# A change to a kernel

A Trainium2 kernel in raw Bass. Each change is traced through the code before it is run; then its result is given, and at the end why.

## The inputs

The reference program's inputs, by name, type and shape:

~~~text
x: float32 [8, 256, 256]
ctx_1024: float32 [8, 120, 256]
L0_attn_Wq: float32 [256, 1024]
L0_attn_Wk: float32 [256, 1024]
L0_attn_Wv: float32 [256, 1024]
L0_attn_Wo: float32 [1024, 256]
L0_attn_bo: float32 [256]
L0_xattn_Wq: float32 [256, 256]
L0_xattn_Wk: float32 [256, 256]
L0_xattn_Wv: float32 [256, 256]
L0_xattn_gru_wih: float32 [768, 256]
L0_xattn_gru_whh: float32 [768, 256]
L0_xattn_gru_bih: float32 [768]
L0_xattn_gru_bhh: float32 [768]
L0_xattn_slot_norm_w: float32 [256]
L0_xattn_input_norm_w: float32 [256]
L0_ffn_gate_w: float32 [256, 8]
L0_ffn_gate_b: float32 [8]
L0_ffn_sh_w1: float32 [256, 1024]
L0_ffn_sh_b1: float32 [1024]
L0_ffn_sh_w2: float32 [1024, 256]
L0_ffn_sh_b2: float32 [256]
L0_ffn_ew1: float32 [8, 256, 1024]
L0_ffn_eb1: float32 [8, 1024]
L0_ffn_ew2: float32 [8, 1024, 256]
L0_ffn_eb2: float32 [8, 256]
~~~

## The kernel

This version passes the check below. Parts that the changes do not touch are left out, as marked.

~~~python
from contextlib import ExitStack
import concourse.bass as bass
from concourse import mybir
F32 = mybir.dt.float32
F16 = mybir.dt.float16
BF16 = mybir.dt.bfloat16
U32 = mybir.dt.uint32
ALU = mybir.AluOpType
ACT = mybir.ActivationFunctionType
AX = mybir.AxisListType.X
ds = bass.ds
P = 128
WS = 64.0
LN_EPS = 1e-5
RMS_EPS = 1e-6
SUM_EPS = 1e-6
TOP_EPS = 1e-9
class Stage:
    def __init__(self, nc, ctx, name, steps=("done",), unit=1, ahead=1):
        self.sem = ctx.enter_context(nc.semaphore(name))
        self.steps, self.unit, self.ahead = list(steps), unit, ahead
        if ahead:
            nc.gpsimd.sem_inc(self.sem, unit * len(self.steps) * ahead)
    def did(self, step, instruction):
        assert step in self.steps
        instruction.then_inc(self.sem, self.unit)
    def at(self, item, step=None):
        i = len(self.steps) - 1 if step is None else self.steps.index(step)
        return item * (self.unit * len(self.steps)) + self.unit * (len(self.steps) * self.ahead + i + 1)
def need(engine, stage, item, step=None):
    value = stage.at(item, step)
    if isinstance(value, int) and value <= 0:
        return
    engine.wait_ge(stage.sem, value)
def settle(engine, spare):
    engine.sem_inc(spare, 1)
def three_passes(pe, out, pairs, **kw):
    products = [(w[i], a[j]) for w, a in pairs for i, j in ((0, 0), (0, 1), (1, 0))]
    for n, (w, a) in enumerate(products):
        last = pe.matmul(out, w, a, start=n == 0, stop=n == len(products) - 1, **kw)
    return last
def decoder_layer(nc, a, out):
    PE, SC, VE, PO, SY = nc.tensor, nc.scalar, nc.vector, nc.gpsimd, nc.sync
    NB, S, D = a["x"].shape
    M = a["ctx_1024"].shape[1]
    INNER = a["L0_attn_Wq"].shape[1]
    HD = 64
    E, _, I = a["L0_ffn_ew1"].shape
    T = NB * S
    NT, DC, IC = T // P, D // P, I // P
    PAIRS = INNER // P
    G3 = 3 * D
    GT = 512
    NG = T // GT
    BG = GT // S
    ITERS = 3
    TG = GT // P
    NTILE = 2 * T // P + E - 1
    SCALE = float(HD) ** -0.5
    XSCALE = float(D) ** -0.5
    top = ExitStack()
    with top:
        def sb(ctx, name, shape, dt=F32):
            return ctx.enter_context(nc.sbuf_tensor(name, shape, dt))
        ps = top.enter_context(nc.psum_tensor("ps", [P, 8, 512], F32))
        def stage(ctx, name, *steps, unit=1, ahead=1):
            return Stage(nc, ctx, name, steps or ("done",), unit, ahead)
        spare = {e: top.enter_context(nc.semaphore(f"spare_{k}")) for e, k in ((SC, "sc"), (VE, "ve"))}
        ident = sb(top, "ident", [P, P])
# ... lines 70 to 73 left out
        powh = sb(top, "powh", [P, 8])
        iota = sb(top, "iota", [P, E])
        iotai = sb(top, "iotai", [P, E], mybir.dt.int32)
        xs = sb(top, "xs", [P, NT, D])
# ... lines 78 to 82 left out
        rows_x = nc.dram_tensor("rows_x", [NTILE * P, D], F32, kind="Internal").ap()
        rows_y = nc.dram_tensor("rows_y", [NTILE * P, D], F32, kind="Internal").ap()
# ... lines 85 to 102 left out
        SY.dma_start(rows_x.rearrange("(t p) d -> p t d", p=P),
                     zrow[:, :].unsqueeze(1).broadcast_to((P, NTILE, D))).then_inc(zeroed.sem, 16)
        need(VE, const, 0)
        constv.did("mask", VE.tensor_copy(mask[:, :], maskf[:, :]))
        constv.did("identb", VE.tensor_copy(identb[:, :], ident[:, :]))
        constv.did("iota", VE.tensor_copy(iota[:, :], iotai[:, :]))
        def cut(v, hi, lo, src, chain, names, scale=WS):
            chain.did(names[0], v.tensor_scalar(hi, src, scale, None, ALU.mult))
            return chain, names[1], (lambda: v.scalar_tensor_tensor(lo, src, scale, hi, ALU.mult, ALU.subtract))
        with ExitStack() as c:
# ... lines 113 to 120 left out
            prob = sb(c, "prob", [P, 2, 384])
# ... lines 122 to 124 left out
            nmx = sb(c, "nmx", [P, 2, 2])
            den = sb(c, "den", [P, 2, 2])
# ... lines 127 to 141 left out
            nc.all_engine_barrier()
            SY.dma_start(xs[:, :, :], a["x"].rearrange("b (t p) d -> p (b t) d", p=P)).then_inc(ld_xs.sem, 16)
            bo_row = a["L0_attn_bo"].rearrange("(o d) -> o d", o=1)
            SY.dma_start(bo[:, :], bo_row.broadcast_to((P, D))).then_inc(ld_bo.sem, 16)
            zero.did("qpad", VE.memset(qpad[:, :, :], 0.0))
            srcs = [a[f"L0_attn_W{k}"].rearrange("(c p) n -> p c n", p=P) for k in "qkv"]
            srcs.append(a["L0_attn_Wo"].rearrange("(s p) n -> p s n", p=P))
            for n, src in enumerate(srcs):
                need(SC, w_cut, n - 2)
                st = wst[n % 2]
                dst = st[:, :, :] if n < 3 else st[:, :, :].rearrange("p c n -> p (c n)").rearrange(
                    "p (s n) -> p s n", s=PAIRS)
                SC.dma_start(dst, src).then_inc(ld_w[n % 2].sem, 16)
            for n in range(4):
                need(VE, ld_w[n % 2], n // 2)
# ... lines 157 to 162 left out
                w_cut.did("hi", VE.tensor_scalar(hi, src, WS, None, ALU.mult))
                need(VE, w_cut, n, "hi")
                w_cut.did("lo", VE.scalar_tensor_tensor(lo, src, WS, hi, ALU.mult, ALU.subtract))
            need(PO, ld_xs, 0)
            need(PO, ld_bo, 0)
            bo_add.did("done", PO.tensor_tensor(
                xs[:, :, :], xs[:, :, :], bo[:, :].unsqueeze(1).broadcast_to((P, NT, D)), ALU.add))
            need(PE, const, 0, "ident")
            xv = a["x"].rearrange("b (t p) d -> b p t d", p=P)
            with nc.Fori(0, NB // 2) as i:
                for u in range(2):
                    b = i * 2 + u
                    need(SY, x_tr, b - 2)
                    SY.dma_start(xin[u][:, :, :], xv[b]).then_inc(ld_x[u].sem, 16)
                    need(PE, ld_x[u], i)
                    need(PE, x_lo, b - 2)
# ... lines 179 to 188 left out
                    x_lo.did("done", VE.tensor_tensor(xT[1][:, :, ds(b * S, S)], pv,
                                                      xT[0][:, :, ds(b * S, S)], ALU.subtract))
# ... lines 191 to 221 left out
            def project_out(n):
                need(SC, qk_mm, n)
                need(SC, s_mm, n - 1)
                qkv_ev.did("k", SC.mul(kT[:, :], ps[:, 0, S:2 * S], 1 / WS))
                for h in range(2):
                    r = slice(HD * h, HD * h + HD)
                    qkv_ev.did(f"q{h}", SC.mul(qpad[r, h, :], ps[r, 0, 0:S], 1 / WS))
            def values_out(n, u):
                need(VE, v_mm, n)
                need(VE, o_mm, n - 2)
                v_ev.did("done", VE.tensor_scalar(v_sb[u][:, :, :], ps[:, 1, 0:S].rearrange("p (t n) -> p t n", n=P),
                                                  1 / WS, None, ALU.mult))
            def scores(m, u):
                need(PE, qkv_ev, m)
                need(PE, expo, m - 2)
                bank = (2, 6)[u]
                for h in range(2):
                    for t in range(2):
                        o = ps[:, bank + h, 0:P] if t == 0 else ps[:, bank + h, P:3 * P]
                        PE.matmul(o, qpad[:, h, t * P:t * P + P], kT[:, 0:(t + 1) * P], start=True, stop=False)
                        mm = PE.matmul(ps[:, bank + h, 2 * P * t:2 * P * t + P], identb[:, :], mask[:, :],
                                       start=False, stop=True)
                s_mm.did("done", mm)
            def maxima(m, u):
                sv = ps[:, 2:4, :] if u == 0 else ps[:, 6:8, :]
                need(VE, s_mm, m)
                need(VE, expo, m - 1)
                smax.did("q0", VE.tensor_reduce(mx[:, :, 0:1], sv[:, :, 0:P], AX, ALU.max))
                smax.did("q1", VE.tensor_reduce(mx[:, :, 1:2], sv[:, :, P:3 * P], AX, ALU.max))
                need(VE, smax, m, "q1")
                smax.did("neg", VE.tensor_scalar(nmx[:, :, :], mx[:, :, :], -SCALE, None, ALU.mult))
            def exponentials(m, u, h):
                sv = ps[:, 2:4, :] if u == 0 else ps[:, 6:8, :]
                if h == 0:
                    need(SC, smax, m)
                    need(SC, pt_mm, m - 1)
                    need(SC, norm, m - 1)
                if True:
                    for t in range(2):
                        r = slice(0, P) if t == 0 else slice(P, 3 * P)
                        expo.did(f"h{h}q{t}", SC.activation(prob[:, h, r], sv[:, h, r], ACT.Exp,
                                                            bias=nmx[:, h, t:t + 1], scale=SCALE,
                                                            accum_out=den[:, h, t:t + 1]))
            def normalise(m):
                need(VE, expo, m)
                norm.did("recip", VE.reciprocal(rden[:, :, :], den[:, :, :]))
                need(VE, norm, m, "recip")
                for h in range(2):
                    for t in range(2):
                        r = slice(0, P) if t == 0 else slice(P, 3 * P)
                        norm.did(f"h{h}q{t}", VE.tensor_scalar(prob[:, h, r], prob[:, h, r], rden[:, h, t:t + 1],
                                                               None, ALU.mult))
            def transpose_prob(m):
                need(PE, norm, m)
                need(PE, pt_ev, m - 1)
                need(PE, o_ev, m - 1)
                for h in range(2):
                    for blk in range(3):
                        mm = PE.transpose(ps[:, 4 + h, blk * P:blk * P + P], prob[:, h, blk * P:blk * P + P],
                                          ident[:, :])
                pt_mm.did("done", mm)
                need(VE, pt_mm, m)
                need(VE, o_mm, m - 1)
                pt_ev.did("done", VE.tensor_copy(pT[:, :, :], ps[:, 4:6, 0:384]))
            def weigh_values(m, u, slot, batch):
# ... lines 287 to 289 left out
                for t, key, cols_ in ((0, 0, 0), (1, 0, P), (1, 1, 2 * P)):
                    for h in range(2):
                        r = slice(HD * h, HD * h + HD)
                        mm = PE.matmul(ps[r, 4 + t, 384:512], v_sb[u][:, key, r], pT[:, h, cols_:cols_ + P],
                                       start=key == 0, stop=key == t, skip_group_check=True)
                o_mm.did("done", mm)
                need(VE, o_mm, m)
                need(VE, y_mm, batch - 1)
                hi, lo = (o[:, slot, :].rearrange("p (t q) -> p t q", t=2) for o in oT)
                o_ev.did("hi", VE.tensor_copy(hi, ps[:, 4:6, 384:512]))
                need(VE, o_ev, m, "hi")
                o_ev.did("lo", VE.tensor_tensor(lo, ps[:, 4:6, 384:512], hi, ALU.subtract))
            def output_projection(b, last_item, projected):
                need(PE, o_ev, last_item)
# ... lines 304 to 314 left out
                ln.did("add", VE.scalar_tensor_tensor(y, ps[:, 0, :].rearrange("p (t n) -> p t n", n=D), 1 / WS, y,
                                                      ALU.mult, ALU.add))
# ... lines 317 to 325 left out
                ln.did("eps", VE.tensor_scalar(ve[:, :].unsqueeze(2), mv[:, :, 1:2], LN_EPS, None, ALU.add))
                need(PO, ln, b, "eps")
                ln_pow.did("done", PO.tensor_tensor(rstd[:, :], ve[:, :], powh[:, 0:2], ALU.pow))
                need(VE, ln_pow, b)
                for t in range(2):
                    ln.did(f"out{t}", VE.tensor_scalar(tile[t], tile[t], mv[:, t, 0:1], rstd[:, t:t + 1],
                                                       ALU.subtract, ALU.mult))
            def step(n, u, b, p, qkv=True, mid=True, pv=True, pv_slot=None, pv_batch=None, y_read=-1):
                if mid:
                    scores(n - 1, 1 - u)
# ... lines 336 to 357 left out
            def inner(b):
                with nc.Fori(1, PAIRS // 2) as k:
                    for u in range(2):
                        step(b * PAIRS + k * 2 + u, u, b, k * 2 + u, pv_slot=k * 2 + (u - 2), pv_batch=b, y_read=b - 1)
            step(0, 0, 0, 0, mid=False, pv=False)
            step(1, 1, 0, 1, pv=False)
            inner(0)
            with nc.Fori(1, NB) as b:
                for u in range(2):
                    step(b * PAIRS + u, u, b, u, pv_slot=PAIRS - 2 + u, pv_batch=b - 1, y_read=b - 2)
                output_projection(b - 1, b * PAIRS - 1, b * PAIRS + 1)
                inner(b)
            N = NB * PAIRS
            step(N, 0, None, None, qkv=False, pv_slot=PAIRS - 2, pv_batch=NB - 1)
            step(N + 1, 1, None, None, qkv=False, mid=False, pv_slot=PAIRS - 1, pv_batch=NB - 1)
            output_projection(NB - 1, N - 1, N - 1)
            nc.all_engine_barrier()
        slots = sb(mid, "slots", [P, DC, T])
        with ExitStack() as c:
            whh = [sb(c, f"whh{i}", [P, DC, G3], F16) for i in range(2)]
            vw = [sb(c, f"vw{i}", [P, NB, G3], F16) for i in range(2)]
            kq = [sb(c, f"kq{i}", [P, DC, NB * M], F16) for i in range(2)]
            b_tz = sb(c, "b_tz", [P, 6])
            bih = sb(c, "bih", [P, 6])
            bhh = sb(c, "bhh", [P, 6])
            with ExitStack() as q:
                wk, wq, wv = (sb(q, f"x_{k}", [P, DC, D]) for k in ("wk", "wq", "wv"))
                wn = [sb(q, f"gw{i}", [P, G3 // P, D]) for i in range(2)]
                wihT = sb(q, "wihT", [P, DC, G3])
                whhT = sb(q, "whhT", [P, DC, G3])
                wa = sb(q, "wa", [P, DC, D])
                wb = sb(q, "wb", [P, DC, G3])
                ctxt = sb(q, "ctxt", [P, NB, D])
                pnT = sb(q, "pnT", [P, DC, NB * M])
                kqf = sb(q, "kqf", [P, NB * M])
                vwf = sb(q, "vwf", [P, G3])
                sqc = sb(q, "sqc", [P, D])
                ssc = sb(q, "ssc", [P, NB])
                rc = sb(q, "rc", [P, NB])
                nw = sb(q, "nw", [P, 2, DC])
                snw = sb(q, "snw", [P, DC])
                ld = stage(q, "x_ld", unit=16)
                line = stage(q, "x_line")
                nc.all_engine_barrier()
                loads = [
                    (wk[:, :, :], a["L0_xattn_Wk"].rearrange("(c p) n -> p c n", p=P)),
                    (wq[:, :, :], a["L0_xattn_Wq"].rearrange("(c p) n -> p c n", p=P)),
                    (wv[:, :, :], a["L0_xattn_Wv"].rearrange("(c p) n -> p c n", p=P)),
                    (wn[0][:, :, :], a["L0_xattn_gru_wih"].rearrange("(c p) n -> p c n", p=P)),
                    (wn[1][:, :, :], a["L0_xattn_gru_whh"].rearrange("(c p) n -> p c n", p=P)),
                    (ctxt[0:M, :, :], a["ctx_1024"].rearrange("b m d -> m b d")),
                    (bih[:, :], a["L0_xattn_gru_bih"].rearrange("(c p) -> p c", p=P)),
                    (bhh[:, :], a["L0_xattn_gru_bhh"].rearrange("(c p) -> p c", p=P)),
                    (nw[:, 0, :], a["L0_xattn_input_norm_w"].rearrange("(c p) -> p c", p=P)),
                    (nw[:, 1, :], a["L0_xattn_slot_norm_w"].rearrange("(c p) -> p c", p=P)),
                ]
                for n, (dst, src) in enumerate(loads):
                    SY.dma_start(dst, src, allow_slow_non_contiguous=n >= 6).then_inc(ld.sem, 16)
                for eng in (PE, SC, VE):
                    need(eng, ld, len(loads) - 1)
                count = [0]
                def after(engine):
                    need(engine, line, count[0] - 1)
                def made(ins):
                    line.did("done", ins)
                    count[0] += 1
                def run(engine, make):
                    after(engine)
                    made(make())
                run(VE, lambda: VE.tensor_tensor(b_tz[:, :], bih[:, :], bhh[:, :], ALU.add))
                run(VE, lambda: VE.tensor_scalar(b_tz[:, :], b_tz[:, :], 0.5, None, ALU.mult))
                run(VE, lambda: VE.tensor_scalar(bhh[:, :], bhh[:, :], 0.5, None, ALU.mult))
                run(VE, lambda: VE.tensor_scalar(snw[:, :], nw[:, 1, :], XSCALE * WS, None, ALU.mult))
                for b in range(NB):
                    run(SC, lambda: SC.activation(sqc[0:M, :], ctxt[0:M, b, :], ACT.Square,
                                                  accum_out=ssc[0:M, b:b + 1]))
                run(VE, lambda: VE.tensor_scalar(ssc[0:M, :], ssc[0:M, :], 1.0 / D, RMS_EPS, ALU.mult, ALU.add))
                run(PO, lambda: PO.tensor_tensor(rc[0:M, :], ssc[0:M, :], powh[0:M, 0:NB], ALU.pow))
                run(VE, lambda: VE.tensor_tensor(ctxt[0:M, :, :], ctxt[0:M, :, :],
                                                 rc[0:M, :].unsqueeze(2).broadcast_to((M, NB, D)), ALU.mult))
                for ch in range(DC):
                    after(PE)
                    for b in range(NB):
                        tr = PE.transpose(ps[:, b // 4, (b % 4) * M:(b % 4) * M + M],
                                          ctxt[0:M, b, ch * P:ch * P + P], ident[0:M, 0:M])
                    made(tr)
                    run(VE, lambda: VE.tensor_scalar(
                        pnT[:, ch, :].rearrange("p (k m) -> p k m", k=2), ps[:, 0:2, 0:4 * M], nw[:, 0, ch:ch + 1],
                        None, ALU.mult))
                    for w, wt in ((wn[0], wihT), (wn[1], whhT)):
                        after(PE)
                        for g in range(G3 // P):
                            tr = PE.transpose(ps[:, g // 3, (g % 3) * P:(g % 3) * P + P],
                                              w[:, g, ch * P:ch * P + P], ident[:, :])
                        made(tr)
                        run(VE, lambda: VE.tensor_copy(wt[:, ch, :].rearrange("p (k m) -> p k m", k=2),
                                                       ps[:, 0:2, 0:3 * P]))
                run(VE, lambda: VE.tensor_scalar(whh[0][:, :, :], whhT[:, :, :], WS, None, ALU.mult))
                run(VE, lambda: VE.scalar_tensor_tensor(whh[1][:, :, :], whhT[:, :, :], WS, whh[0][:, :, :],
                                                        ALU.mult, ALU.subtract))
                for e in range(DC):
                    after(PE)
                    for f in range(DC):
                        PE.matmul(ps[:, 0, 0:D], wk[:, f, e * P:e * P + P], wq[:, f, :], start=f == 0,
                                  stop=f == DC - 1)
                    for k in range(2):
                        for f in range(DC):
                            mm = PE.matmul(ps[:, 1 + k, 0:3 * P], wv[:, f, e * P:e * P + P],
                                           wihT[:, f, k * 3 * P:(k + 1) * 3 * P], start=f == 0, stop=f == DC - 1)
                    made(mm)
                    run(VE, lambda: VE.tensor_copy(wa[:, e, :], ps[:, 0, 0:D]))
                    run(VE, lambda: VE.tensor_copy(wb[:, e, :].rearrange("p (k m) -> p k m", k=2),
                                                   ps[:, 1:3, 0:3 * P]))
                half = NB * M // 2
                for d in range(DC):
                    after(PE)
                    for k in range(2):
                        for e in range(DC):
                            mm = PE.matmul(ps[:, k, 0:half], wa[:, e, d * P:d * P + P],
                                           pnT[:, e, k * half:(k + 1) * half], start=e == 0, stop=e == DC - 1)
                    made(mm)
                    run(VE, lambda: VE.tensor_scalar(kqf[:, :].rearrange("p (k m) -> p k m", k=2), ps[:, 0:2, 0:half],
                                                     snw[:, d:d + 1], None, ALU.mult))
                    run(VE, lambda: VE.tensor_copy(kq[0][:, d, :], kqf[:, :]))
                    run(VE, lambda: VE.tensor_tensor(kq[1][:, d, :], kqf[:, :], kq[0][:, d, :], ALU.subtract))
                for b in range(NB):
                    after(PE)
                    for k in range(2):
                        for e in range(DC):
                            mm = PE.matmul(ps[0:M, k, 0:3 * P], pnT[:, e, b * M:(b + 1) * M],
                                           wb[:, e, k * 3 * P:(k + 1) * 3 * P], start=e == 0, stop=e == DC - 1)
                    made(mm)
                    run(VE, lambda: VE.tensor_scalar(vwf[0:M, :].rearrange("p (k m) -> p k m", k=2),
                                                     ps[0:M, 0:2, 0:3 * P], WS, None, ALU.mult))
                    run(VE, lambda: VE.tensor_copy(vw[0][0:M, b, :], vwf[0:M, :]))
                    run(VE, lambda: VE.tensor_tensor(vw[1][0:M, b, :], vwf[0:M, :], vw[0][0:M, b, :], ALU.subtract))
                for t in range(NT):
                    after(PE)
                    for ch in range(DC):
                        tr = PE.transpose(ps[:, 0, ch * P:ch * P + P], xs[:, t, ch * P:ch * P + P], ident[:, :])
                    made(tr)
                    run(VE, lambda: VE.tensor_copy(slots[:, :, t * P:t * P + P],
                                                   ps[:, 0, 0:2 * P].rearrange("p (c t) -> p c t", c=DC)))
                nc.all_engine_barrier()
            sh = [[sb(c, f"s{i}{g}", [P, DC, GT], F16) for i in range(2)] for g in range(NG)]
            sq = sb(c, "sq", [P, DC, GT])
            diag = [sb(c, f"diag{i}", [P, TG, P]) for i in range(2)]
            rr = [sb(c, f"rr{i}", [P, GT]) for i in range(2)]
            sc = sb(c, "sc", [P, BG, S])
            ex = sb(c, "ex", [P, BG, S])
            an = sb(c, "an", [P, GT])
            anh = [[sb(c, f"an{i}{u}", [P, GT], F16) for i in range(2)] for u in range(2)]
            msq = sb(c, "msq", [P, TG])
            rms = sb(c, "rms", [P, TG])
            gmx = sb(c, "gmx", [P, BG])
            gneg = sb(c, "gneg", [P, BG])
            gden = sb(c, "gden", [P, BG])
            grec = sb(c, "grec", [P, BG])
            cse = sb(c, "cse", [P, TG])
            crec = sb(c, "crec", [P, TG])
            tr_, tz, hn, t1, t2, nn, dl = (sb(c, k, [P, GT]) for k in ("tr_", "tz", "hn", "t1", "t2", "nn", "dl"))
            R_sc = stage(c, "R_sc", "hi", "sq", "rr", ahead=2)
            R_ve = stage(c, "R_ve", "lo", "msq", "diag", "sc", ahead=2)
            R_po = stage(c, "R_po", ahead=2)
            R_pe = stage(c, "R_pe", "ss", "rb", "sc", ahead=2)
            A_sc = stage(c, "A_sc", "e0", "e1", "rr", "hi", ahead=2)
            A_ve = stage(c, "A_ve", "mx", "neg", "recip", "m0", "m1", "cse", "crec", "diag", "an", "lo", ahead=2)
            A_pe = stage(c, "A_pe", "cs", "rb", ahead=2)
            G_pe = stage(c, "G_pe", "r", "z", "hn", "xn", ahead=2 * NG)
            G_sc = stage(c, "G_sc", "tr", "tz", "hn", "nn", ahead=2)
            G_ve = stage(c, "G_ve", "t1", "t2", "u", "out", ahead=2 * NG)
            G_po = stage(c, "G_po", ahead=2)
            nc.all_engine_barrier()
            def along_free(dst, values):
                return VE.tensor_tensor(dst[:, :, :], ident[:, :].unsqueeze(1).broadcast_to((P, TG, P)),
                                        values[:, :].unsqueeze(2).broadcast_to((P, TG, P)), ALU.mult)
            def first_of_tiles(bank):
                return ps[:, bank, :].rearrange("p (t n) -> p t n", n=P)[:, :, 0:1]
            def r_parts(n, g):
                hi, lo = sh[g]
                src = slots[:, :, g * GT:(g + 1) * GT]
                need(SC, G_ve, 2 * (n - NG) + 1)
                need(SC, G_pe, 2 * (n - NG) + 1)
                R_sc.did("hi", SC.copy(hi[:, :, :], src))
                need(SC, R_pe, n - 1, "ss")
                R_sc.did("sq", SC.activation(sq[:, :, :], src, ACT.Square))
                need(VE, R_sc, n, "hi")
                R_ve.did("lo", VE.tensor_tensor(lo[:, :, :], src, hi[:, :, :], ALU.subtract))
            def r_norm(n, g):
                need(PE, R_sc, n, "sq")
# ... lines 548 to 559 left out
                R_po.did("done", PO.tensor_tensor(rms[:, :], msq[:, :], powh[:, 0:TG], ALU.pow))
# ... lines 561 to 585 left out
            def a_softmax(n):
# ... lines 587 to 599 left out
                for k in range(BG):
                    A_ve.did(f"m{k}", VE.tensor_scalar(ex[0:M, k, :], ex[0:M, k, :], grec[0:M, k:k + 1], None,
                                                       ALU.mult))
            def a_sums(n, r_behind=True):
                need(PE, A_ve, n, "m1")
                if r_behind:
# ... lines 606 to 616 left out
                A_ve.did("diag", along_free(diag[1], crec))
            def a_weights(n, u, r_behind=True):
                need(PE, A_ve, n, "diag")
                if r_behind:
# ... lines 621 to 633 left out
                A_ve.did("lo", VE.tensor_tensor(anh[u][1][0:M, :], an[0:M, :], anh[u][0][0:M, :], ALU.subtract))
# ... lines 635 to 678 left out
            def gru_out(n, u, g, ch):
# ... lines 680 to 686 left out
                G_po.did("done", PO.tensor_tensor(dl[:, :], h, nn[:, :], ALU.subtract))
# ... lines 688 to 690 left out
                G_ve.did("out", VE.scalar_tensor_tensor(h, dl[:, :], 0.5, nn[:, :], ALU.mult, ALU.add))
            def step(n, g, r_next=True, a_next=True):
                u, g2 = g % 2, (g + 2) % NG
                if a_next:
# ... lines 695 to 726 left out
        with ExitStack() as c:
# ... lines 728 to 732 left out
            st = sb(c, "st", [P, TG, 6])
# ... lines 734 to 754 left out
            nc.all_engine_barrier()
            SY.dma_start(gw[:, :, :], a["L0_ffn_gate_w"].rearrange("(c p) e -> p c e", p=P)).then_inc(ld.sem, 16)
            SY.dma_start(gb[:, :], a["L0_ffn_gate_b"].rearrange("(o d) -> o d", o=1).broadcast_to((P, E))).then_inc(
                ld.sem, 16)
            tri_s.did("ones", PO.memset(tri[:, :], 1.0))
# ... lines 760 to 764 left out
            gcut.did("hi", VE.tensor_scalar(gwh[0][:, :, :], gw[:, :, :], WS, None, ALU.mult))
            need(VE, gcut, 0, "hi")
            gcut.did("lo", VE.scalar_tensor_tensor(gwh[1][:, :, :], gw[:, :, :], WS, gwh[0][:, :, :], ALU.mult,
                                                   ALU.subtract))
# ... lines 769 to 771 left out
            def bc(t, n=E):
                return t.unsqueeze(2).broadcast_to((P, t.shape[1], n))
            class Line:
                def __init__(self, start):
                    self.start, self.k = start, 0
                def run(self, engine, make, alone=False):
                    engine.wait_ge(line.sem, self.start + self.k + 1)
                    if alone:
                        settle(engine, spare[engine])
                    self.k += 1
                    line.did("done", make())
            def last_of(f, n):
                for t in range(n):
                    ins = f(t)
                return ins
            def cols(g):
                return ds(g * GT, GT)
# ... lines 789 to 793 left out
                def back():
                    for t in range(TG):
                        for ch in range(DC):
                            tr = PE.transpose(ps[:, t // 2, (t % 2) * D + ch * P:(t % 2) * D + ch * P + P],
                                              stg[:, ch, t * P:t * P + P], ident[:, :])
                    return tr
# ... lines 800 to 808 left out
                def forth():
                    for ch in range(DC):
                        for t in range(TG):
                            tr = PE.transpose(ps[:, 2 + ch, t * P:t * P + P], y[:, t, ch * P:ch * P + P], ident[:, :])
                    return tr
# ... lines 814 to 817 left out
                def gates():
                    for t in range(TG):
                        x = [[xT[h][:, ch, ds(g * GT + t * P, P)] for h in range(2)] for ch in range(DC)]
                        w = [[gwh[h][:, ch, :] for h in range(2)] for ch in range(DC)]
                        mm = three_passes(PE, ps[:, 4, t * E:t * E + E], list(zip(x, w)))
                    return mm
# ... lines 824 to 846 left out
            def counts():
                rhs = both[:, :, :].rearrange("p t e -> p (t e)")
                PE.matmul(ps[:, 0, 0:P], tri[:, :], rhs, start=True, stop=True)
                return PE.matmul(ps[:, 1, 0:P], ones[:, :], rhs, start=True, stop=True)
# ... lines 851 to 887 left out
        with ExitStack() as c:
# ... lines 889 to 896 left out
            def half(t, k, n, dt=F16):
                v = t[:, :] if t.dtype == dt else t[:, :].bitcast(dt)
                return v[:, k * n:(k + 1) * n]
# ... lines 900 to 922 left out
            for k in range(2):
                for t in range(NT):
                    PO.indirect_dma_start(rows_x, bass.IndirectOffsetOnAxis(ap=idx0[:, k, t:t + 1], axis=0),
                                          xs[:, t, :], None).then_inc(scat.sem, 16)
            SY.dma_start(b1s[:, :], a["L0_ffn_sh_b1"].rearrange("(c p) -> p c", p=P),
                         allow_slow_non_contiguous=True).then_inc(ld_b.sem, 16)
            SY.dma_start(b2s[:, :], a["L0_ffn_sh_b2"].rearrange("(o d) -> o d", o=1).broadcast_to((P, D))).then_inc(
                ld_b.sem, 16)
            SY.dma_start(b1e[:, :, :].rearrange("p e c -> p (e c)"),
                         a["L0_ffn_eb1"].rearrange("e (c p) -> p (e c)", p=P),
                         allow_slow_non_contiguous=True).then_inc(ld_b.sem, 16)
            def piece_of(w1, w2, j):
                if j < DC:
                    return w1.rearrange("(c p) n -> p c n", p=P)[:, j, :]
                j -= DC
                return w2.rearrange("(c p) n -> p c n", p=P)[:, j * IC // 2:(j + 1) * IC // 2, :]
            def fetch(q, j, w1, w2):
                if not isinstance(q, int):
                    need(SY, cut_p, (q - 2) * 4 + j)
                dst = piece[j][:, :] if j < DC else piece[j][:, :].rearrange("p (c n) -> p c n", n=D)
                SY.dma_start(dst, piece_of(w1, w2, j)).then_inc(ld_p[j].sem, 16)
            def cut_piece(q, j, st, item, hi, lo):
                need(VE, ld_p[j], q)
                src = piece[j][:, :]
                st.did("hi", VE.tensor_scalar(hi, src, WS, None, ALU.mult))
                need(VE, st, item, "hi")
                st.did("lo", VE.scalar_tensor_tensor(lo, src, WS, hi, ALU.mult, ALU.subtract))
            def fetch_expert(e):
                for j in range(4):
                    fetch(e + 1, j, a["L0_ffn_ew1"][e], a["L0_ffn_ew2"][e])
            def cut_expert(e, j):
                flat = [[w[i][:, e, :, :].rearrange("p c n -> p (c n)") for i in range(2)] for w in (e1, e2)]
                hi, lo = (v[:, (j % 2) * I:(j % 2 + 1) * I] for v in flat[j // 2])
                cut_piece(e + 1, j, cut_p, e * 4 + j, hi, lo)
# ... lines 957 to 981 left out
                    H_lo.did("done", VE.tensor_tensor(hh[k % 2][1], hf[k % 2], hh[k % 2][0], ALU.subtract))
                    cut_expert(g * 2 + k // 4, k % 4)
                def down(k):
                    m = g * IC + k
                    need(PE, H_lo, m)
                    if k == 0:
                        need(PE, O_ev, g - 1)
                    for t in range(TG):
                        o = ps[:, 4 + t, 0:D]
                        for n_, (i, j) in enumerate(((0, 0), (0, 1), (1, 0))):
                            mm = PE.matmul(o, hh[k % 2][i][:, t * P:t * P + P], s2c[j][:, k, :],
                                           start=k == 0 and n_ == 0, stop=k == IC - 1 and n_ == 2)
                    O_pe.did(f"{k}", mm)
# ... lines 995 to 1022 left out
            nc.all_engine_barrier()
            SY.dma_start(b2e, a["L0_ffn_eb2"].rearrange("(o e) d -> o e d", o=1).broadcast_to((P, E, D))).then_inc(
                ld_b2.sem, 16)
            need(VE, ld_b2, 0)
            rx = rows_x.rearrange("(t p) d -> t p d", p=P)
            ry = rows_y.rearrange("(t p) d -> t p d", p=P)
            def load_rows(i, u):
                need(SY, T_pe, i - 2)
                SY.dma_start(xg[u], rx[i]).then_inc(X_ld[u].sem, 16)
            def turn(i, u, half_i):
                need(PE, X_ld[u], half_i)
                need(PE, T_lo, i - 1)
                for ch in range(DC):
                    mm = PE.transpose(ps[:, 7, ch * P:ch * P + P], xg[u][:, ch * P:ch * P + P], ident[:, :])
                T_pe.did("done", mm)
                pv = ps[:, 7, 0:D].rearrange("p (c t) -> p c t", c=DC)
                need(SC, T_pe, i)
                need(SC, U_pe, i - 2)
                T_hi.did("done", SC.copy(xgT[u][0], pv))
                need(VE, T_hi, i)
                T_lo.did("done", VE.tensor_tensor(xgT[u][1], pv, xgT[u][0], ALU.subtract))
            def expert_of(i):
                return [e.value_load(tile_e[0:1, ds(i, 1)], min_val=0, max_val=E - 1) for e in (PE, VE)]
            def front(i, u, te, tv):
                need(PE, T_lo, i)
                for q in range(2):
                    need(PE, U_z, i - 2, str(q))
                    for k in range(4 * q, 4 * q + 4):
                        w = [[e1[h][:, ds(te, 1), ch, k * P:k * P + P].squeeze(1) for h in range(2)]
                             for ch in range(DC)]
                        x = [[xgT[u][h][:, ch, :] for h in range(2)] for ch in range(DC)]
                        mm = three_passes(PE, ps[:, 2 * u + q, (k % 4) * P:(k % 4) * P + P], list(zip(w, x)))
                    U_pe.did(str(q), mm)
                for q in range(2):
                    z = zf[:, q * GT:(q + 1) * GT]
                    need(VE, U_pe, i, str(q))
                    need(VE, U_lo, i - 1)
                    bias = b1e[:, ds(tv, 1), 4 * q:4 * q + 4].squeeze(1).unsqueeze(2).broadcast_to((P, 4, P))
                    U_z.did(str(q), VE.scalar_tensor_tensor(z.rearrange("p (k t) -> p k t", k=4),
                                                            ps[:, 2 * u + q, :].rearrange("p (k t) -> p k t", k=4),
                                                            1 / WS, bias, ALU.mult, ALU.add))
                    need(SC, U_z, i, str(q))
                    U_g.did(f"g{q}", SC.activation(z, z, ACT.Gelu_apprx_tanh))
                zz = zf.rearrange("p (k t) -> p k t", k=IC)
                need(SC, U_g, i, "g1")
                need(SC, D_pe, i - 2)
                U_g.did("hi", SC.copy(he[u][0], zz))
                need(VE, U_g, i)
                U_lo.did("done", VE.tensor_tensor(he[u][1], zz, he[u][0], ALU.subtract))
            def back(i, u, half_i, te, tv):
                need(PE, U_lo, i)
                need(PE, D_ev, i - 2)
                h = [[he[u][j][:, k, :] for j in range(2)] for k in range(IC)]
                w = [[e2[j][:, ds(te, 1), k, :].squeeze(1) for j in range(2)] for k in range(IC)]
                D_pe.did("done", three_passes(PE, ps[:, 4 + u, 0:D], list(zip(h, w))))
                need(VE, D_pe, i)
                need(VE, Y_st[u], half_i - 1)
                D_ev.did("done", VE.scalar_tensor_tensor(yo[u][:, :], ps[:, 4 + u, 0:D], 1 / WS,
                                                         b2e[:, ds(tv, 1), :].squeeze(1), ALU.mult, ALU.add))
                need(SY, D_ev, i)
                SY.dma_start(ry[i], yo[u][:, :]).then_inc(Y_st[u].sem, 16)
            need(PE, cut_p, 4 * E - 1)
            load_rows(0, 0)
            load_rows(1, 1)
            turn(0, 0, 0)
            front(0, 0, *expert_of(0))
            turn(1, 1, 0)
            def expert_step(i, u, half_i):
                this, following = expert_of(i), expert_of(i + 1)
                load_rows(i + 2, u)
                front(i + 1, 1 - u, *following)
                turn(i + 2, u, half_i + 1)
                back(i, u, half_i, *this)
            with nc.Fori(0, NTILE // 2 - 1) as h:
                expert_step(h * 2, 0, h)
                expert_step(h * 2 + 1, 1, h)
            i = NTILE - 3
            expert_step(i, 0, i // 2)
            this, following = expert_of(i + 1), expert_of(i + 2)
            front(i + 2, 0, *following)
            back(i + 1, 1, i // 2, *this)
            back(i + 2, 0, i // 2 + 1, *following)
            gat = [stage(c, f"gat{k}", unit=16, ahead=0) for k in range(4)]
            C_ve = stage(c, "C_ve")
            nc.all_engine_barrier()
            need(PO, Y_st[0], NTILE // 2)
            need(PO, Y_st[1], NTILE // 2 - 1)
            for n in range(2 * NT):
                t, k = n // 2, n % 2
                buf = piece[n % 4][:, 0:D]
                need(PO, C_ve, n - 4)
                PO.indirect_dma_start(buf, None, rows_y,
                                      bass.IndirectOffsetOnAxis(ap=idx0[:, k, t:t + 1], axis=0)).then_inc(
                    gat[n % 4].sem, 16)
                need(VE, gat[n % 4], n // 4)
                need(VE, C_ve, n - 1)
                C_ve.did("done", VE.scalar_tensor_tensor(xs[:, t, :], buf, top_w[:, k, t:t + 1], xs[:, t, :],
                                                         ALU.mult, ALU.add))
            nc.all_engine_barrier()
        with ExitStack() as c:
            st = sb(c, "st3", [P, NT, 6])
            mv3 = sb(c, "mv3", [P, NT, 2])
            ve3 = sb(c, "ve3", [P, NT])
            rs3 = sb(c, "rs3", [P, NT])
            p3 = sb(c, "p3", [P, NT])
            f_ve = stage(c, "f_ve", "st", "ag")
            f_v1 = stage(c, "f_v1", "pow0", "eps")
            f_po = stage(c, "f_po")
            f_out = stage(c, "f_out")
            stored = stage(c, "stored", unit=16)
            nc.all_engine_barrier()
            f_v1.did("pow0", VE.memset(p3[:, :], -0.5))
            for t in range(NT):
                f_ve.did("st", VE.bn_stats(st[:, t, :], xs[:, t, :]))
                need(VE, f_ve, t, "st")
                f_ve.did("ag", VE.bn_aggr(mv3[:, t, :], st[:, t, :]))
            need(VE, f_ve, NT - 1)
            f_v1.did("eps", VE.tensor_scalar(ve3[:, :].unsqueeze(2), mv3[:, :, 1:2], LN_EPS, None, ALU.add))
            need(PO, f_v1, 0)
            f_po.did("done", PO.tensor_tensor(rs3[:, :], ve3[:, :], p3[:, :], ALU.pow))
            need(VE, f_po, 0)
            ov = out.rearrange("b (t p) d -> p (b t) d", p=P)
            for t in range(NT):
                f_out.did("done", VE.tensor_scalar(xs[:, t, :], xs[:, t, :], mv3[:, t, 0:1], rs3[:, t:t + 1],
                                                   ALU.subtract, ALU.mult))
                if t % 4 == 3:
                    need(SY, f_out, t)
                    SY.dma_start(ov[:, t - 3:t + 1, :], xs[:, t - 3:t + 1, :]).then_inc(stored.sem, 16)
            need(SY, stored, NT // 4 - 1)
NORM_STEPS = 14
_INS = ['x', 'ctx_1024', 'L0_attn_Wq', 'L0_attn_Wk', 'L0_attn_Wv', 'L0_attn_Wo', 'L0_attn_bo',
        'L0_xattn_Wq', 'L0_xattn_Wk', 'L0_xattn_Wv', 'L0_xattn_gru_wih', 'L0_xattn_gru_whh',
        'L0_xattn_gru_bih', 'L0_xattn_gru_bhh', 'L0_xattn_slot_norm_w', 'L0_xattn_input_norm_w',
        'L0_ffn_gate_w', 'L0_ffn_gate_b', 'L0_ffn_sh_w1', 'L0_ffn_sh_b1', 'L0_ffn_sh_w2', 'L0_ffn_sh_b2',
        'L0_ffn_ew1', 'L0_ffn_eb1', 'L0_ffn_ew2', 'L0_ffn_eb2']
_OUT = ((8, 256, 256), 'float32')
def kernel(**inputs):
    import numpy as _np
    import concourse.bacc as _bacc
    from concourse.bass_utils import run_bass_kernel_spmd as _run
    nc = _bacc.Bacc("TRN2", target_bir_lowering=False, num_devices=1)
    arrays, args = {}, {}
    for name in _INS:
        v = _np.ascontiguousarray(inputs[name])
        arrays[f"in_{name}"] = v
        args[name] = nc.dram_tensor(f"in_{name}", v.shape, mybir.dt.from_np(v.dtype), kind="ExternalInput").ap()
    out = nc.dram_tensor("out_0", _OUT[0], mybir.dt.from_np(_np.dtype(_OUT[1])), kind="ExternalOutput").ap()
    decoder_layer(nc, args, out)
    r = _run(nc, [arrays], core_ids=[0])
    return r.results[0]["out_0"]
~~~

## The check

Each version is built for the chip and then run in the instruction-level simulator with its race detector on. The run must end, and the outputs must be finite and agree with the reference within bounds. A version can fail by a data race, a semaphore race, a deadlock, NaN or inf, wrong values, a read of memory that it has not written, or a refusal by the build. The simulator fills memory that was never written with NaN and refuses most reads of bytes that still belong to an earlier tile.

## Change 1, to the kernel above

~~~diff
--- before.py
+++ after.py
@@ -256,12 +256,11 @@
                     need(SC, smax, m)
                     need(SC, pt_mm, m - 1)
                     need(SC, norm, m - 1)
-                if True:
-                    for t in range(2):
-                        r = slice(0, P) if t == 0 else slice(P, 3 * P)
-                        expo.did(f"h{h}q{t}", SC.activation(prob[:, h, r], sv[:, h, r], ACT.Exp,
-                                                            bias=nmx[:, h, t:t + 1], scale=SCALE,
-                                                            accum_out=den[:, h, t:t + 1]))
+                for t in range(2):
+                    r = slice(0, P) if t == 0 else slice(P, 3 * P)
+                    expo.did(f"h{h}q{t}", SC.activation(prob[:, h, r], sv[:, h, r], ACT.Exp,
+                                                        bias=nmx[:, h, t:t + 1], scale=SCALE,
+                                                        accum_out=den[:, h, t:t + 1]))
             def normalise(m):
                 need(VE, expo, m)
                 norm.did("recip", VE.reciprocal(rden[:, :, :], den[:, :, :]))
@@ -390,7 +389,6 @@
                 ctxt = sb(q, "ctxt", [P, NB, D])
                 pnT = sb(q, "pnT", [P, DC, NB * M])
                 kqf = sb(q, "kqf", [P, NB * M])
-                vwf = sb(q, "vwf", [P, G3])
                 sqc = sb(q, "sqc", [P, D])
                 ssc = sb(q, "ssc", [P, NB])
                 rc = sb(q, "rc", [P, NB])
@@ -398,6 +396,10 @@
                 snw = sb(q, "snw", [P, DC])
                 ld = stage(q, "x_ld", unit=16)
                 line = stage(q, "x_line")
+                V_pe = stage(q, "V_pe")
+                V_ve = stage(q, "V_ve", "hi", "lo")
+                X_pe = stage(q, "X_pe")
+                X_cp = stage(q, "X_cp")
                 nc.all_engine_barrier()
                 loads = [
                     (wk[:, :, :], a["L0_xattn_Wk"].rearrange("(c p) n -> p c n", p=P)),
@@ -480,24 +482,31 @@
                                                      snw[:, d:d + 1], None, ALU.mult))
                     run(VE, lambda: VE.tensor_copy(kq[0][:, d, :], kqf[:, :]))
                     run(VE, lambda: VE.tensor_tensor(kq[1][:, d, :], kqf[:, :], kq[0][:, d, :], ALU.subtract))
+                after(PE)
                 for b in range(NB):
-                    after(PE)
+                    pair = slice(2 * (b % 2), 2 * (b % 2) + 2)
+                    need(PE, V_ve, b - 2)
                     for k in range(2):
                         for e in range(DC):
-                            mm = PE.matmul(ps[0:M, k, 0:3 * P], pnT[:, e, b * M:(b + 1) * M],
+                            mm = PE.matmul(ps[0:M, pair.start + k, 0:3 * P], pnT[:, e, b * M:(b + 1) * M],
                                            wb[:, e, k * 3 * P:(k + 1) * 3 * P], start=e == 0, stop=e == DC - 1)
-                    made(mm)
-                    run(VE, lambda: VE.tensor_scalar(vwf[0:M, :].rearrange("p (k m) -> p k m", k=2),
-                                                     ps[0:M, 0:2, 0:3 * P], WS, None, ALU.mult))
-                    run(VE, lambda: VE.tensor_copy(vw[0][0:M, b, :], vwf[0:M, :]))
-                    run(VE, lambda: VE.tensor_tensor(vw[1][0:M, b, :], vwf[0:M, :], vw[0][0:M, b, :], ALU.subtract))
-                for t in range(NT):
-                    after(PE)
+                    V_pe.did("done", mm)
+                    hi, lo = (vw[i][0:M, b, :].rearrange("p (k m) -> p k m", k=2) for i in range(2))
+                    need(VE, V_pe, b)
+                    V_ve.did("hi", VE.tensor_scalar(hi, ps[0:M, pair, 0:3 * P], WS, None, ALU.mult))
+                    need(VE, V_ve, b, "hi")
+                    V_ve.did("lo", VE.scalar_tensor_tensor(lo, ps[0:M, pair, 0:3 * P], WS, hi, ALU.mult,
+                                                           ALU.subtract))
+                for g in range(NG):
+                    pair = slice(4 + 2 * (g % 2), 6 + 2 * (g % 2))
+                    need(PE, X_cp, g - 2)
                     for ch in range(DC):
-                        tr = PE.transpose(ps[:, 0, ch * P:ch * P + P], xs[:, t, ch * P:ch * P + P], ident[:, :])
-                    made(tr)
-                    run(VE, lambda: VE.tensor_copy(slots[:, :, t * P:t * P + P],
-                                                   ps[:, 0, 0:2 * P].rearrange("p (c t) -> p c t", c=DC)))
+                        for t in range(TG):
+                            tr = PE.transpose(ps[:, pair.start + ch, t * P:t * P + P],
+                                              xs[:, g * TG + t, ch * P:ch * P + P], ident[:, :])
+                    X_pe.did("done", tr)
+                    need(SC, X_pe, g)
+                    X_cp.did("done", SC.copy(slots[:, :, g * GT:(g + 1) * GT], ps[:, pair, :]))
                 nc.all_engine_barrier()
             sh = [[sb(c, f"s{i}{g}", [P, DC, GT], F16) for i in range(2)] for g in range(NG)]
             sq = sb(c, "sq", [P, DC, GT])
@@ -1085,13 +1094,13 @@
             load_rows(0, 0)
             load_rows(1, 1)
             turn(0, 0, 0)
+            turn(1, 1, 0)
             front(0, 0, *expert_of(0))
-            turn(1, 1, 0)
             def expert_step(i, u, half_i):
                 this, following = expert_of(i), expert_of(i + 1)
                 load_rows(i + 2, u)
+                turn(i + 2, u, half_i + 1)
                 front(i + 1, 1 - u, *following)
-                turn(i + 2, u, half_i + 1)
                 back(i, u, half_i, *this)
             with nc.Fori(0, NTILE // 2 - 1) as h:
                 expert_step(h * 2, 0, h)
@@ -1104,9 +1113,25 @@
             back(i + 2, 0, i // 2 + 1, *following)
             gat = [stage(c, f"gat{k}", unit=16, ahead=0) for k in range(4)]
             C_ve = stage(c, "C_ve")
+            N_st = stage(c, "N_st", "st", "ag")
+            N_ve = stage(c, "N_ve", "eps", *(f"n{t}" for t in range(TG)))
+            N_po = stage(c, "N_po")
+            stored = stage(c, "stored", unit=16)
+            st3, mv3, ve3, rs3 = (sb(c, k, [P, TG, w]) for k, w in (("st3", 6), ("mv3", 2), ("ve3", 1), ("rs3", 1)))
             nc.all_engine_barrier()
             need(PO, Y_st[0], NTILE // 2)
             need(PO, Y_st[1], NTILE // 2 - 1)
+            ov = out.rearrange("b (t p) d -> p (b t) d", p=P)
+            def scales(q):
+                need(PO, N_ve, q, "eps")
+                N_po.did("done", PO.tensor_tensor(rs3[:, :, 0], ve3[:, :, 0], powh[:, 0:TG], ALU.pow))
+            def normalised(q):
+                need(VE, N_po, q)
+                for t in range(TG):
+                    x = xs[:, q * TG + t, :]
+                    N_ve.did(f"n{t}", VE.tensor_scalar(x, x, mv3[:, t, 0:1], rs3[:, t, 0:1], ALU.subtract, ALU.mult))
+                need(SY, N_ve, q)
+                SY.dma_start(ov[:, q * TG:(q + 1) * TG, :], xs[:, q * TG:(q + 1) * TG, :]).then_inc(stored.sem, 16)
             for n in range(2 * NT):
                 t, k = n // 2, n % 2
                 buf = piece[n % 4][:, 0:D]
@@ -1114,41 +1139,27 @@
                 PO.indirect_dma_start(buf, None, rows_y,
                                       bass.IndirectOffsetOnAxis(ap=idx0[:, k, t:t + 1], axis=0)).then_inc(
                     gat[n % 4].sem, 16)
+                if n % (2 * TG) == 4 and t > TG:
+                    scales(t // TG - 1)
+                if n % (2 * TG) == 5 and t > TG:
+                    normalised(t // TG - 1)
                 need(VE, gat[n % 4], n // 4)
                 need(VE, C_ve, n - 1)
                 C_ve.did("done", VE.scalar_tensor_tensor(xs[:, t, :], buf, top_w[:, k, t:t + 1], xs[:, t, :],
                                                          ALU.mult, ALU.add))
-            nc.all_engine_barrier()
-        with ExitStack() as c:
-            st = sb(c, "st3", [P, NT, 6])
-            mv3 = sb(c, "mv3", [P, NT, 2])
-            ve3 = sb(c, "ve3", [P, NT])
-            rs3 = sb(c, "rs3", [P, NT])
-            p3 = sb(c, "p3", [P, NT])
-            f_ve = stage(c, "f_ve", "st", "ag")
-            f_v1 = stage(c, "f_v1", "pow0", "eps")
-            f_po = stage(c, "f_po")
-            f_out = stage(c, "f_out")
-            stored = stage(c, "stored", unit=16)
-            nc.all_engine_barrier()
-            f_v1.did("pow0", VE.memset(p3[:, :], -0.5))
-            for t in range(NT):
-                f_ve.did("st", VE.bn_stats(st[:, t, :], xs[:, t, :]))
-                need(VE, f_ve, t, "st")
-                f_ve.did("ag", VE.bn_aggr(mv3[:, t, :], st[:, t, :]))
-            need(VE, f_ve, NT - 1)
-            f_v1.did("eps", VE.tensor_scalar(ve3[:, :].unsqueeze(2), mv3[:, :, 1:2], LN_EPS, None, ALU.add))
-            need(PO, f_v1, 0)
-            f_po.did("done", PO.tensor_tensor(rs3[:, :], ve3[:, :], p3[:, :], ALU.pow))
-            need(VE, f_po, 0)
-            ov = out.rearrange("b (t p) d -> p (b t) d", p=P)
-            for t in range(NT):
-                f_out.did("done", VE.tensor_scalar(xs[:, t, :], xs[:, t, :], mv3[:, t, 0:1], rs3[:, t:t + 1],
-                                                   ALU.subtract, ALU.mult))
-                if t % 4 == 3:
-                    need(SY, f_out, t)
-                    SY.dma_start(ov[:, t - 3:t + 1, :], xs[:, t - 3:t + 1, :]).then_inc(stored.sem, 16)
-            need(SY, stored, NT // 4 - 1)
+                if k == 1:
+                    j = t % TG
+                    need(VE, C_ve, n)
+                    need(VE, N_ve, t // TG - 1)
+                    N_st.did("st", VE.bn_stats(st3[:, j, :], xs[:, t, :]))
+                    need(VE, N_st, t, "st")
+                    N_st.did("ag", VE.bn_aggr(mv3[:, j, :], st3[:, j, :]))
+                if n % (2 * TG) == 2 * TG - 1:
+                    need(VE, N_st, t)
+                    N_ve.did("eps", VE.tensor_scalar(ve3[:, :, :], mv3[:, :, 1:2], LN_EPS, None, ALU.add))
+            scales(NG - 1)
+            normalised(NG - 1)
+            need(SY, stored, NG - 1)
 NORM_STEPS = 14
 _INS = ['x', 'ctx_1024', 'L0_attn_Wq', 'L0_attn_Wk', 'L0_attn_Wv', 'L0_attn_Wo', 'L0_attn_bo',
         'L0_xattn_Wq', 'L0_xattn_Wk', 'L0_xattn_Wv', 'L0_xattn_gru_wih', 'L0_xattn_gru_whh',
~~~

### Trace

1. The diff, in order.
 - `exponentials`: an `if True:` wrapper is dropped. It touches `prob`, `den` and `expo`.
 - Cross-attention setup: `vwf` goes, and stages `V_pe`, `V_ve` (hi, lo), `X_pe`, `X_cp` come in.
 - Value products: these now alternate bank pairs 0-1 and 2-3, writing `vw[0]` and `vw[1]` straight from PSUM.
 - `slots` fill: `NG` groups, bank pairs 4-5 and 6-7, with the copy moved to ScalarE.
 - Expert pipeline: `turn` moves ahead of `front`, both in the prologue and in `expert_step`. It touches bank 7, `xgT`, and `T_*`/`U_*`.
 - Combine: the final LayerNorm moves into the gather loop. It adds `N_st`, `N_ve`, `N_po`, `stored`, `st3`, `mv3`, `ve3`, `rs3`; the old last block and its barrier go.

2. Sizes. The output is (8, 256, 256), so `NB`=8, `S`=256, `D`=256, `T`=2048, `NT`=16, `DC`=2, `G3`=768. Then `GT`=512, `NG`=4, `TG`=4. `counts` sends `both` as "p (t e)" into `ps[:, 0, 0:P]`, so `NT*E`=128, `E`=8 and `NTILE`=32+7=39.

3. `if True`. The same four activations come out under the same steps. Nothing changes.

4. Value products: can PE overwrite a bank pair that is still being read? `need(PE, V_ve, b - 2)` gives at(-2)=-4+2+2=0 for b=0, so it is skipped. For b=1 it gives 2, met by the pre-increment issued before the barrier. For b=2 it gives 4, reached after hi(0) and lo(0). For b=7 it is at(5)=14, after lo(5). PE is then in banks 2-3 while VE may read 0-1 for b=6. Each pair is rewritten only after its last reader.

5. Are the inputs ready? `after(PE)` runs once before the loop and waits on the last line step, the `kq[1]` subtraction. Every line step waits for the one before it, so `wb` and `pnT` are complete. The read of `hi` by `lo` is guarded by `need(VE, V_ve, b, "hi")`; the Trainium skill's VectorE page warns that a same-engine read after write needs this. The operands have one PSUM tensor and one SBUF tensor, [M, 2, 384] each, and WS=64 is a power of two, so the result is the old one. `vwf` has no printed reader left.

6. `slots`: does the grouped layout match? For g=3, PE transposes tiles 12..15 into banks 6 and 7 (ch 0 and 1), columns t*128. The copy reads `ps[:, 6:8, :]`, [P, 2, 512], into `slots[:, :, 1536:2048]`. The layout is (channel, token) on both sides. `need(PE, X_cp, g - 2)` is skipped for g=0, is 1 for g=1, and is 2 for g=2, after copy 0. ScalarE may read PSUM and write SBUF. Banks 4-7 are not used earlier in this setup, and the barrier opening it separates attention. The trailing `nc.all_engine_barrier()` precedes the readers of `slots`.

7. Expert reorder: does early `turn(i+2)` overwrite an `xgT[u]` still in use? `need(SC, U_pe, i - 2)`, called with i+2, waits for U_pe(i), the last read of that buffer by `front(i)`. `T_lo` follows `T_hi`, so it is behind the same wait. Bank 7 is guarded by `need(PE, T_lo, i - 1)`, here T_lo(i+1), issued a step earlier.

8. Could the reorder make a cycle? In step i, PE runs transposes(i+2), front(i+1), back(i). VE runs T_lo(i+2), U_z/U_lo(i+1), D_ev(i). SC runs T_hi(i+2), gelu/hi(i+1). The load of i+2 waits on T_pe(i), and on SY it sits behind the store of i-1, whose D_ev(i-1) is in the previous step. Every wait points backward. The tail also fits: i=36 turns 38 and fronts 37, then front(38), back(37), back(38) follow. No cycle here.

9. Combine, PO and constants. `powh` is in `top` and is already the exponent of `R_po` over `0:TG`. Its fill is in left-out lines. The four new tiles take 4*(6+2+1+1)*4=160 bytes per partition; the total is in left-out lines, so no sum is formed.

10. Combine: when do the scheduled calls happen? `if n % (2 * TG) == 4 and t > TG` fires at n=12, 20, 28 (t=6, 10, 14); n=4 has t=2 and is excluded. `== 5` fires `normalised` at n=13, 21, 29 for q=0, 1, 2. Group 3 is handled after the loop. `eps` is issued at n=7, 15, 23, 31.

11. Statistics buffers are one group deep, with `j = t % TG`. The guard against overwriting `mv3` before `normalised` reads it is `need(VE, N_ve, t // TG - 1)`, on each odd n. For t=0..3 this is item -1: at(-1) = -5 + 5 + 5 = 5, met by the pre-increment of 5 (five steps, ahead=1). So n=1, 3, 5, 7 pass. At n=7, `N_ve.did("eps", ...)` brings the semaphore to 6.

12. Next group, n=9: t=4, k=1, t//TG-1=0. The wait is at(0) = 0 + (5 + 4 + 1) = 10. Who supplies the missing four? Only `N_ve.did(f"n{t}", VE.tensor_scalar(x, x, ...))` in `normalised(0)`, called at n=13. Those are VE instructions that come after the n=9 wait in VE's own stream.

13. Can anything else raise `N_ve`? Its only increments are the initial `sem_inc` of 5, `eps`, and `n0`..`n3`, the last five all on VE. `eps` of group 1 is at n=15, later still. Between n=7 and n=9 VE issues only n=8's `C_ve` and n=9's `C_ve`. `normalised` is emitted once per q, and n=5 did not call it because `t > TG` is false at t=2. The semaphore therefore stays at 6 against a wait for 10.

14. Effect on the others. VE executes its stream in order, so it stops for good at n=9. PO passes `scales(0)` at n=12, because `eps` is there. Its gather for n=13 needs C_ve(9), which is already issued, so it goes out. The gather for n=14 needs C_ve(10), which never comes. SY stops at `need(SY, N_ve, 0)`, also 10. No engine is left to release VE.

15. Weighing. The setup rewrite and the expert reorder close on their own waits. The combine loop makes VE wait for `N_ve` item 0 at n=9, four loop trips before VE's own code that produces it; this holds on every schedule and needs no timing accident. The small space growth is the only uncertain earlier refusal, and it is unlikely. The forecast is a hang in the gather loop: VE waiting on itself.

Verdict before the run: it deadlocks (chance of passing: 3 in 100).

### Result

The version deadlocked.

~~~text
DeadlockException: Deadlock detected!
simulate(): machine quiescent with 5 timeline(s) still parked — deadlock:
  Core 0: DVE waits for an instruction of its own.
  The program has branches, so an instruction said to be still to come may never run.
  Core 0: DVE is stuck at I-8303 (BNStats, kernel.py:1154): N_ve (Sem187) is 6 and must be >= 10. DVE I-8339 (TensorScalarPtr, kernel.py:1132) would add 1, but comes 11 instructions after this wait, on the same engine; 18 more instructions would add to it.
  Core 0: SP is stuck at I-8344 (DMACopy, kernel.py:1134): N_ve (Sem187) is 6 and must be >= 10. DVE I-8339 (TensorScalarPtr, kernel.py:1132) would add 1, but comes 11 instructions after I-8303, where DVE is stuck; 18 more instructions would add to it.
  Core 0: PL is stuck at I-8355 (RegisterMove, just before kernel.py:1139): C_ve (Sem185) is 11 and must be >= 12. DVE I-8312 (TensorScalarPtr, kernel.py:1148) would add 1, but comes 3 instructions after I-8303, where DVE is stuck; 21 more instructions would add to it.
~~~

## Trying a fix

Steps 11 to 13 found this: DVE holds `N_ve` at 6 and wants 10 at the n=9 `bn_stats`, while `n0`..`n3` of item 0 come from its own `normalised(0)` at n=13. The guard protects a one-group `mv3`, so `mv3` needs two groups and a guard two items back.

~~~diff
--- before.py
+++ after.py
@@ -1118,5 +1118,6 @@
             N_po = stage(c, "N_po")
             stored = stage(c, "stored", unit=16)
-            st3, mv3, ve3, rs3 = (sb(c, k, [P, TG, w]) for k, w in (("st3", 6), ("mv3", 2), ("ve3", 1), ("rs3", 1)))
+            st3, ve3, rs3 = (sb(c, k, [P, TG, w]) for k, w in (("st3", 6), ("ve3", 1), ("rs3", 1)))
+            mv3 = sb(c, "mv3", [P, 2 * TG, 2])
             nc.all_engine_barrier()
             need(PO, Y_st[0], NTILE // 2)
@@ -1130,5 +1131,6 @@
                 for t in range(TG):
                     x = xs[:, q * TG + t, :]
-                    N_ve.did(f"n{t}", VE.tensor_scalar(x, x, mv3[:, t, 0:1], rs3[:, t, 0:1], ALU.subtract, ALU.mult))
+                    N_ve.did(f"n{t}", VE.tensor_scalar(x, x, mv3[:, (q % 2) * TG + t, 0:1], rs3[:, t, 0:1],
+                                                       ALU.subtract, ALU.mult))
                 need(SY, N_ve, q)
                 SY.dma_start(ov[:, q * TG:(q + 1) * TG, :], xs[:, q * TG:(q + 1) * TG, :]).then_inc(stored.sem, 16)
@@ -1151,11 +1153,12 @@
                     j = t % TG
                     need(VE, C_ve, n)
-                    need(VE, N_ve, t // TG - 1)
+                    need(VE, N_ve, t // TG - 2)
                     N_st.did("st", VE.bn_stats(st3[:, j, :], xs[:, t, :]))
                     need(VE, N_st, t, "st")
-                    N_st.did("ag", VE.bn_aggr(mv3[:, j, :], st3[:, j, :]))
+                    N_st.did("ag", VE.bn_aggr(mv3[:, t % (2 * TG), :], st3[:, j, :]))
                 if n % (2 * TG) == 2 * TG - 1:
                     need(VE, N_st, t)
-                    N_ve.did("eps", VE.tensor_scalar(ve3[:, :, :], mv3[:, :, 1:2], LN_EPS, None, ALU.add))
+                    m0 = (t // TG % 2) * TG
+                    N_ve.did("eps", VE.tensor_scalar(ve3[:, :, :], mv3[:, m0:m0 + TG, 1:2], LN_EPS, None, ALU.add))
             scales(NG - 1)
             normalised(NG - 1)
~~~

Groups 2 and 3 now wait at n=17 and n=25 for `normalised(0)` and `normalised(1)`, issued at n=13 and n=21; groups 0 and 1 need nothing new. `ve3` and `rs3` stay one group deep, because `N_po` and the count behind `eps` order their reuse. `mv3` grows by 32 bytes per partition. A race or wrong value hidden behind the hang is the main risk left, and it looks small. Chance of passing: 90 in 100.

The patched version passed the check.

The pass confirms that two groups of `mv3` with the guard two items back free VectorE, and that no second fault lay behind the hang in the simulator; the patched version was not run on a chip. It cures the fault: reuse of `mv3` is still guarded, now by a wait whose supplier is issued earlier. It gives up no part of the change, only 32 bytes per partition. The schedule is another place to mend, not tried: with `scales(0)` and `normalised(0)` emitted before the guard at n=9, the supplier would come before the wait.

## Why change 1 failed

The rule comes from the code and the message: an engine cannot pass a wait when increments that it still needs come only from instructions later in its own stream. A chip would hang too (not run); the Trainium skill's big-picture page gives each engine one instruction stream. Before the change the normalisation had its own block behind a barrier, and its statistics tiles held all `NT` tiles, so no slot was reused and no such guard was needed.

The trace in hindsight. Steps 11 to 13 decide the case and hold, and the message bears out step 14's picture of the other engines. The doubt about space in step 9 is settled for the simulated build, which ran, and the patched version with its larger `mv3` also built. The patched version keeps the setup rewrite and the expert reorder, so steps 3 to 8 gain a simulator pass. The fill of `powh` in step 9 is in left-out lines; that the patched version's outputs agree with the reference bears it out.

To carry over. When a final stage is folded into a loop with a delay, compare each buffer-reuse wait with the trip at which its supplier is emitted on the same engine; if the supplier comes after the next group's reuse wait in that engine's stream, a buffer one group deep makes that engine wait for itself.
